# A change to a kernel

A Trainium2 kernel in raw Bass. Each change is traced through the code before it is run; then its result is given, and at the end why.

## The inputs

From the reference program:

~~~python
kernel_name = 'mk_conv_seq_d2_conv_nchw64_d1e6c0'
~~~

The reference program's inputs, by name, type and shape:

~~~text
x: float32 [16, 64, 128, 128]
L0_conv_lpf: float32 [7]
L1_conv_fg_w1: float32 [16, 64]
L1_conv_fg_w2: float32 [64, 16]
L1_conv_q_w: float32 [64, 64]
L1_conv_q_b: float32 [64]
L1_conv_sr1_w: float32 [64, 64, 8, 8]
L1_conv_sr1_b: float32 [64]
L1_conv_ln1_g: float32 [64]
L1_conv_ln1_b: float32 [64]
L1_conv_kv1_w: float32 [64, 128]
L1_conv_kv1_b: float32 [128]
L1_conv_sr2_w: float32 [64, 64, 16, 16]
L1_conv_sr2_b: float32 [64]
L1_conv_ln2_g: float32 [64]
L1_conv_ln2_b: float32 [64]
L1_conv_kv2_w: float32 [64, 128]
L1_conv_kv2_b: float32 [128]
L1_conv_dw_w: float32 [64, 1, 3, 3]
L1_conv_proj_w: float32 [64, 64]
L1_conv_proj_b: float32 [64]
~~~

## The kernel

This version passes the check below. Parts that the changes do not touch are left out, as marked.

~~~python
from contextlib import ExitStack
import numpy as np
import concourse.bass as bass
from concourse import mybir
F32 = mybir.dt.float32
BF16 = mybir.dt.bfloat16
ALU = mybir.AluOpType
ACT = mybir.ActivationFunctionType
AX = mybir.AxisListType
B, C, S = 16, 64, 128
NPIX = S * S
HALF = NPIX // 2
# ... lines 13 to 15 left out
WAITS = 4
ORDER = [*range(33, 65), *range(33), *range(65, 128)]
AHEAD = 2
# ... lines 19 to 23 left out
CUTS = [HALF * i // NP for i in range(NP + 1)]
# ... lines 25 to 38 stand in the diff
    SMALL[_n] = (_off, _w)
# ... lines 40 to 55 stand in the diff
            return ctx.enter_context(nc.sbuf_tensor(name, shape, dt))
# ... lines 57 to 59 left out
        R1 = sb("R1", [128, 10240])
        R2 = sb("R2", [128, 8448])
        Z = sb("Z", [128, C, S])
        R4 = sb("R4", [128, 8448])
        W = sb("Wk", [128, 3072])
        st = sb("st", [128, 80])
        sB = sb("sB", [128, C])
        ones = sb("ones", [64, 128])
# ... lines 68 to 71 left out
        ps = ctx.enter_context(nc.psum_tensor("ps", [128, 8, 512], F32))
        def c(name, rows=128):
            o, w = SMALL[name]
            return cst[0:rows, o:o + w]
# ... lines 76 to 80 left out
        XH = [(R4, R2)[k // 4][:, o:o + 1024].rearrange("p (c w) -> p c w", c=8)
              for k, o in enumerate([0, 1024, 2048, 3072, 4352, 5376, 6400, 7424])]
        RE = R1[:, 0:C * KH].rearrange("p (c k) -> p c k", c=C)
        IM = R1[:, C * KH:2 * C * KH].rearrange("p (c k) -> p c k", c=C)
        MAG = R4[:, 0:66 * C].rearrange("p (k c) -> p k c", c=C)
        GATE = R4[:, 66 * C:132 * C].rearrange("p (k c) -> p k c", c=C)
        MAGT = R2[:, 0:33 * 128]
        HID = R2[:, 33 * 128:33 * 128 + 1152]
# ... lines 89 to 102 stand in the diff
        A1 = [W[:, 512 * i:512 * i + 512].rearrange("p (g k) -> p g k", g=4) for i in range(2)]
        A2 = [W[:, 1024 + 512 * i:1536 + 512 * i].rearrange("p (g k) -> p g k", g=4) for i in range(2)]
        RR = [W[:, 2048 + 512 * i:2560 + 512 * i] for i in range(2)]
        XS, XQ, XN, KK = (R2[0:64, 320 * i:320 * i + 320] for i in range(4))
# ... lines 107 to 124 left out
        MR = [W[0:8, 2560 + 256 * i:2816 + 256 * i].bitcast(BF16) for i in range(2)]
        OR = [W[:, 512 * i:512 * i + 512] for i in range(2)]
# ... lines 127 to 142 stand in the diff
        segs = ((0, 256, "1", VP1, 16), (256, 320, "2", VP2, 8))
# ... lines 144 to 146 left out
        mm, mids, lift, uu = st[:, 52:60], st[:, 46:48], st[:, 48:49], st[:, 10:11]
# ... lines 148 to 198 stand in the diff
            for k in range(STEPS):
# ... lines 200 to 210 left out
        def pool_median(e):
            for _ in range(8):
                yield
            for k in range(STEPS):
# ... lines 215 to 217 left out
                e.wait_ge(md_g, 2 + k)
                if k:
                    e.wait_ge(md_raise, k)
                e.tensor_scalar(lift, gg, FEWER, BIG, ALU.is_lt, ALU.mult).then_inc(md_lift, 1)
                e.wait_ge(md_lift, 2 * k + 1)
                e.tensor_tensor(lift, lift, mid, ALU.add).then_inc(md_lift, 1)
            for _ in range(8):
                yield
            for i in range(9):
                if i < 8:
                    t, xs = tmp[:, 1024 * (i % 2):1024 * (i % 2) + 1024], xc[:, 1024 * i:1024 * i + 1024]
                    e.wait_ge(md_ta, i + 1)
                    e.tensor_tensor(t, t, xs, ALU.add).then_inc(md_tb, 1)
# ... lines 231 to 235 left out
        def dve_median(e, halves):
# ... lines 237 to 292 left out
            for i in range(9):
                if i < 8:
# ... lines 295 to 297 left out
                    e.tensor_scalar(t, xs, hi, BIG, ALU.is_le, ALU.mult).then_inc(md_ta, 1)
# ... lines 299 to 307 left out
            e.tensor_copy(row[:, :], ps[0:1, 7, 384:512]).then_inc(md_g, 1)
            e.wait_ge(md_g, STEPS + 3)
# ... lines 310 to 313 left out
            e.tensor_tensor(v2, P0(1, 64), hi[0:64], ALU.subtract).then_inc(md_g, 1)
            e.tensor_scalar(gg[0:64], gg[0:64], -0.5, 0.5, ALU.mult, ALU.add).then_inc(md_got, 1)
            e.wait_ge(md_got, 2 * STEPS + 3)
            e.tensor_tensor(v2, v2, gg[0:64], ALU.mult).then_inc(md_got, 1)
            e.wait_ge(md_got, 2 * STEPS + 4)
            e.tensor_tensor(q, v2, hi[0:64], ALU.add).then_inc(md_got, 1)
            e.wait_ge(md_got, 2 * STEPS + 5)
            e.tensor_scalar(q, q, -1.0, 0.0, ALU.mult, ALU.max).then_inc(md_got, 1)
            e.wait_ge(md_got, 2 * STEPS + 6)
            e.tensor_scalar(dg, c("ident", 64)[:, 0:64], q, None, ALU.mult).then_inc(md_row, 1)
# ... lines 324 to 326 left out
        def load_next(e, it, half):
            src = (xa, xb)[half][bass.ds(it, 1), :, :, :].rearrange("a c t n -> (a t) c n")
            for t in range(2):
                e.dma_start(xc[64 * t:64 * t + 64, 4096 * half:4096 * half + 4096], src[t, :, :]).then_inc(in_xc[half], 16)
# ... lines 331 to 338 stand in the diff
            g, par, k = u // 2, u % 2, u % 3
# ... lines 340 to 349 left out
        def free_levels(e, g):
# ... lines 351 to 445 stand in the diff
                    op.then_inc(f_ps, 1)
                m = n - 1
                if m >= 0:
# ... lines 449 to 452 left out
                    if m > 1:
# ... lines 454 to 461 stand in the diff
                    e.matmul(pi[:, :, 1:64], lhsT=c("cdft"), rhs=S1[k][:, :, 65:128], start=False, stop=True).then_inc(im_ps, 1)
# ... lines 463 to 543 left out
            b6, b7 = [(xfd, 8)], [(xfa, 8)]
# ... lines 545 to 583 left out
            for half in range(2):
                for i, (s0, s1_, n, vp, w) in enumerate(segs):
                    o, _ = SMALL[f"kv{n}w"]
# ... lines 587 to 616 left out
            def scores(t, w):
                u, s4, g2 = t // 4, t % 4, w % 2
# ... lines 619 to 677 left out
            for t in range(NT + 2):
                u, s4, ahead = t // 4, t % 4, t + AHEAD
# ... lines 680 to 699 left out
        def vector(e):
            med = dve_median(e, [None, in_xc[1]])
# ... lines 702 to 737 stand in the diff
                    k = n % 2
                    e.wait_ge(f_ps, n + 1)
# ... lines 740 to 748 stand in the diff
                    e.wait_ge(im_ps, m + 1)
# ... lines 750 to 752 left out
            for grp in range(9):
# ... lines 754 to 760 stand in the diff
            for n in range(18):
                if n < 16:
                    k, s4 = n % 2, slice(4 * n, 4 * n + 4)
# ... lines 764 to 770 left out
                    e.scalar_tensor_tensor(A2[k][:, :, 0:65], IM[:, s4, :], -1.0, gt[:, s4, 0:65],
                                           ALU.mult, ALU.mult).then_inc(av, 1)
                m = n - 2
                if 0 <= m:
                    slot(1)
                    e.wait_ge(xi_ps, m + 1)
                    e.tensor_tensor(XF[:, :, 4 * m:4 * m + 4].rearrange("p w g -> p g w"),
                                    ps[:, 2 + m % 2, :].rearrange("p (g w) -> p g w", g=4), Z[:, 4 * m:4 * m + 4, :],
                                    ALU.add).then_inc(xf, 1)
# ... lines 780 to 787 left out
            def stage(g, j, bk):
# ... lines 789 to 792 left out
                e.scalar_tensor_tensor(RS[j % 2], ps[:, bk, :], c("qb"), QH[g == 2][:, o:o + 512],
                                       ALU.add, ALU.subtract).then_inc(qr, 1)
# ... lines 795 to 862 left out
            def denominators(t):
# ... lines 864 to 869 left out
                e.tensor_tensor(ON.rearrange("p (a d) -> p a d", a=16), heads[:, :, 0:16],
                                RD[t % 2].unsqueeze(2).to_broadcast([128, 16, 16]), ALU.mult).then_inc(on, 1)
            def project_out(t):
                u, s4 = t // 4, t % 4
                w0 = 2 * (16 * (u // 2) + 4 * s4) + u % 2
# ... lines 875 to 878 left out
                e.tensor_tensor(zo_, ps[:, 6, 0:256].rearrange("p (w c) -> p c w", w=4), zo_, ALU.add).then_inc(zo, 1)
# ... lines 880 to 883 left out
            for t in range(NT + 2):
                u, s4, ahead = t // 4, t % 4, t + AHEAD
# ... lines 886 to 899 left out
        def scalar(e):
            med = act_median(e)
# ... lines 902 to 939 stand in the diff
                        mg = MAG[:, 0:65, 4 * (x - 7):4 * (x + 1)]
                        e.wait_ge(mag, x + 1)
                        e.activation(mg, mg, ACT.Sqrt).then_inc(sqt, 1)
            for grp in range(9):
                if grp % 4 == 3 or grp == 8:
                    k, w = (grp // 4) % 2, 512 if grp < 8 else 128
                    rows, o = 128 if grp < 8 else 32, 512 * (grp // 4)
                    e.wait_ge(h_ps, grp // 4 + 1)
                    e.activation(HID[0:rows, o:o + w], ps[0:rows, k, 0:w], ACT.Gelu).then_inc(gelu, 1)
# ... lines 949 to 954 left out
            for n in range(18):
                m = n - 1
                if 0 <= m < 16:
# ... lines 958 to 960 left out
                    e.activation(RR[m % 2], ps[:, m % 2, :], ACT.Copy).then_inc(rr, 1)
# ... lines 962 to 965 left out
            for grp in range(1, 16, 2):
# ... lines 967 to 970 left out
                e.activation(XFT[:, 4 * grp:4 * grp + 4, :], ps[:, 4 + grp % 4, :].rearrange("p (v h) -> p v h", h=S),
                             ACT.Copy).then_inc(xfa, 1)
# ... lines 973 to 993 left out
            def lay_max(t):
# ... lines 995 to 998 left out
                e.activation(MR[t % 2], pb[0:8, :], ACT.Copy).then_inc(mr, 1)
            for t in range(AHEAD):
                lay_max(t)
            for t in range(NT + 2):
                u, s4 = t // 4, t % 4
                live, prev = t < NT, 0 <= t - 1 < NT
                for w in range(10):
                    if w == 8 and prev:
# ... lines 1007 to 1009 left out
                        e.activation(OR[(t - 1) % 2], ps[:, 7, :], ACT.Copy).then_inc(ou, 1)
# ... lines 1011 to 1017 left out
                    if w == 4 and t >= 2:
# ... lines 1019 to 1021 left out
                        e.activation(OX, ps[:, 6, 0:256], ACT.Copy).then_inc(ox, 1)
                    if (t, w) in STAGES:
                        stage(*STAGES[t, w])
        def gpsimd(e):
            med = pool_median(e)
# ... lines 1027 to 1051 stand in the diff
                    e.tensor_tensor(MAG[:, 0:65, 4 * m:4 * m + 4].rearrange("p k g -> p g k"), SQR[k], SQI[k],
                                    ALU.add).then_inc(mag, 1)
            for grp in range(9):
                slot(1)
            for n in range(18):
                if n < 16:
                    k, s4 = n % 2, slice(4 * n, 4 * n + 4)
# ... lines 1059 to 1064 left out
                    e.tensor_tensor(A2[k][:, :, 65:128], RE[:, s4, 1:64], gt[:, s4, 1:64], ALU.mult).then_inc(ap, 1)
# ... lines 1066 to 1082 left out
            for i, (s0, s1_, n, vp, w) in enumerate(segs):
                dst = (VS[:, 0:256] if n == "1" else VS[:, 256:320]).rearrange("p (a b) -> p a b", a=w)
                for t9 in range(9):
                    dx, dy = t9 // 3, t9 % 3
                    sc = cst[0:64, o9 + 3 * dy + dx:o9 + 3 * dy + dx + 1]
                    part = (XS, XN)[t9 % 2][:, 0:w * w].rearrange("p (a b) -> p a b", a=w) if t9 else dst
                    e.tensor_scalar(part, vp[:, dx:dx + w, dy:dy + w], sc, None, ALU.mult).then_inc(kg, 1)
                    steps += 1
                    if t9:
                        e.wait_ge(kg, steps)
                        e.tensor_tensor(dst, dst, part, ALU.add).then_inc(kg, 1)
# ... lines 1094 to 1098 left out
            for t in range(NT + 2):
                u, s4 = t // 4, t % 4
                live, prev = t < NT, 0 <= t - 1 < NT
                for w in range(10):
                    if (t, w) in STAGES:
                        stage(*STAGES[t, w])
                    if w == 9 and live and u == 7:
                        for k in (2 * s4, 2 * s4 + 1):
                            e.wait_ge(in_xh[k], 16)
                            add_median(e, k)
        def sync(e, it):
            load_next(e, it, 1)
            e.wait_ge(av, 8)
            e.wait_ge(ap, 8)
            e.dma_start(TAP1[:, :, :], sr1w).then_inc(in_w1, 16)
            e.dma_start(TAP2[:, 33:65, :], sr2w[:, 33:65, :]).then_inc(in_w2[1], 16)
            e.wait_ge(av, 16)
            e.wait_ge(ap, 16)
            e.dma_start(TAP2[:, 0:33, :], sr2w[:, 0:33, :]).then_inc(in_w2[0], 16)
            e.dma_start(TAP2[:, 65:128, :], sr2w[:, 65:128, :]).then_inc(in_w2[2], 16)
            load_unit(e, 0)
            load_unit(e, 1)
            def lay_max(t):
                u, s4 = t // 4, t % 4
# ... lines 1123 to 1125 left out
                e.dma_start(QS[u % 3][96:104, :, 512 * s4:512 * s4 + 512],
                            MR[t % 2].unsqueeze(1).to_broadcast([8, 4, 512])).then_inc(in_m[t % 2], 16)
            for t in range(AHEAD):
                lay_max(t)
            for t in range(NT):
                u, s4 = t // 4, t % 4
                if t and t + AHEAD - 1 < NT:
                    lay_max(t + AHEAD - 1)
                if u == 6:
                    if s4 == 0:
                        e.wait_ge(q_ps, 16)
                        e.wait_ge(ql, 16)
# ... lines 1138 to 1152 stand in the diff
            e.dma_start(out[bass.ds(it, 1), :, :].rearrange("a h n -> (a h) n"),
                        Z[:, :, :].rearrange("p c w -> p (c w)")).then_inc(stored, 16)
# ... lines 1155 to 1162 stand in the diff
            e.tensor_copy(selk[:, :, :, :].rearrange("p a b c -> p (a b c)"), R2[0:64, 0:1152])
# ... lines 1164 to 1166 left out
            e.tensor_copy(identb[:, :], c("ident"))
            e.memset(ones[:, :], 1.0).then_inc(vm, 1)
# ... lines 1169 to 1171 left out
        def first_scalar(e):
            e.wait_ge(in_xc[0], 32)
            e.wait_ge(in_xc[1], 32)
            for _ in act_median(e):
                pass
        def first_gpsimd(e):
            e.wait_ge(in_xc[0], 32)
            e.wait_ge(in_xc[1], 32)
# ... lines 1180 to 1186 stand in the diff
        def first_sync(e):
            e.dma_start(cst[:, :], small).then_inc(in_c, 16)
            e.dma_start(R2[0:64, 0:1152], lev).then_inc(in_w1, 16)
            e.dma_start(R2[96:104, 2000:3280], msel).then_inc(in_w2[0], 16)
            load_next(e, B - 2, 0)
# ... lines 1192 to 1198 stand in the diff
            e.wait_ge(in_xc[0], 32)
# ... lines 1200 to 1218 left out
def host_layout(inp):
    g = {k[8:] if k.startswith("L") else k: np.asarray(v) for k, v in inp.items()}
    sm = np.zeros((128, NSMALL), np.float32)
    def put(name, a, r0=0):
        o, w = SMALL[name]
        sm[r0:r0 + a.shape[0], o:o + a.shape[1]] = a
# ... lines 1225 to 1234 left out
    wt = np.where((n[:65] == 0) | (n[:65] == 64), 1.0, 2.0)
    put("edft", np.concatenate([np.cos(ang[0:65, :]) * wt[:, None], -2 * np.sin(ang[1:64, :])], 0) * r)
    put("swap", np.abs(n[:, None] - n[None, :]) == 64)
    put("phalf", (n[:, None] % 64 == n[None, :] % 64) * 0.5)
    lp = np.zeros(1024, np.float32)
# ... lines 1240 to 1257 stand in the diff
        w1[64 * k:64 * k + 64, 16 * k:16 * k + 16] = g["fg_w1"].T
        w2[16 * k:16 * k + 16, 64 * k:64 * k + 64] = g["fg_w2"].T
    put("w1", w1)
    put("w2", np.concatenate([w2] * 4, 0))
    qw = np.zeros((128, 128), np.float32)
# ... lines 1263 to 1270 left out
    put("qb", np.tile(g["q_b"], 2).reshape(128, 1))
# ... lines 1272 to 1278 left out
    put("pb", np.tile(g["proj_b"], (128, 1)))
    def taps(w, k):
        return np.ascontiguousarray(w.reshape(64, 64, k, k // 2, 2).transpose(4, 1, 2, 3, 0).reshape(128, k * k // 2, 64))
    lev = np.zeros((64, 3, 4, 96), np.float32)
    for h in range(4):
        for r, p in enumerate((0, 1, 2, 0, 1, 0)):
            lev[16 * h + np.arange(16), p, h, 16 * r + np.arange(16)] = 1
    msel = np.zeros((8, 4, 320), np.float32)
    for h in range(4):
        msel[2 * h:2 * h + 2, h] = -1
    halves = g["x"].reshape(B, C, 2, 2, HALF // 2)
# ... lines 1290 to 1296 stand in the diff
    nc = _bacc.Bacc("TRN2", target_bir_lowering=False, num_devices=1)
    arrays = host_layout(inputs)
    args = [nc.dram_tensor(k, a.shape, F32, kind="ExternalInput").ap() for k, a in arrays.items()]
    args.append(nc.dram_tensor("out_dram", (B, S, C * S), F32, kind="ExternalOutput").ap())
# ... lines 1301 to 1303 left out
~~~

## The check

Each version is built for the chip and then run in the instruction-level simulator with its race detector on. The run must end, and the outputs must be finite and agree with the reference within bounds. A version can fail by a data race, a semaphore race, a deadlock, NaN or inf, wrong values, a read of memory that it has not written, or a refusal by the build. The simulator fills memory that was never written with NaN and refuses most reads of bytes that still belong to an earlier tile.

## Change 1, to the kernel above

~~~diff
--- before.py
+++ after.py
@@ -25,14 +25,14 @@
 MIDS = [a + int(0.46 * (b - a)) for a, b in zip(CUTS, CUTS[1:])]
 SIGNED = sum(b - m for m, b in zip(MIDS, CUTS[1:]))
 FEWER = float(RANK - SIGNED)
-REMW = np.array([61, 62, 63, 64, 65, 66, 125, 126, 127])
-REMY = np.array([128, 129, 130, 131, 132, 256, 257, 258, 259, 260])
+P = C // 2
+MID = 5
 BIG = 1.0e30
 SMALL = {}
 _off = 0
 for _n, _w in (("ident", 128), ("pair", 128), ("ones64", 64), ("cdft", 128), ("sdft", 128), ("nsdft", 128),
                ("fdft", 128), ("edft", 128), ("swap", 128), ("phalf", 128),
-               ("ut", 266), ("dz", 128), ("d0", 64), ("d1", 64), ("ur", 80), ("w1", 32), ("w2", 128), ("qw", 128), ("qb", 1),
+               ("ut", 266), ("d0", 64), ("d1", 64), ("ur", 80), ("dbd", 96), ("dxr", 128), ("dbz", 96), ("bdm", 80), ("w1", 32), ("w2", 128), ("qw", 128), ("qb", 1),
                ("sr1b", 1), ("sr2b", 1), ("ln1g", 1), ("ln1b", 1), ("ln2g", 1), ("ln2b", 1),
                ("kv1w", 128), ("kv2w", 128), ("k1b", 1), ("v1b", 1), ("k2b", 1), ("v2b", 1),
                ("dw", 9), ("pw", 128), ("pb", 64)):
@@ -40,16 +40,16 @@
     _off += _w
 NSMALL = _off
 SIGNALS = (
-    "up_ps t1 yw_ps yr dn_ps vt tr_ps vv z_ps zz xr rup_ps t1r rup2_ps yrr "
+    "up_ps t1 tm yw_ps yr dn_ps vt tr_ps vv vr z_ps zz xr ru_ps rt rw_ps ry rd_ps rb mw_ps my mb mv_ps mq mz_ps mzz zacc "
     "md_v md_p md_cv md_ca md_g md_lift md_raise md_ta md_tb md_got md_mm md_row md_end "
     "f_ps s1 re_ps im_ps sq im sqi mag sqt mz mt_ps mgt h_ps gelu g_ps sig "
     "av ap inv_ps rr xi_ps xf xt_ps xfd xfa "
     "q_ps qh qr qm ql c1_ps c2_ps kd ka kp kg "
     "mx_ps mx m8 lay_ps mr sc_ps ex va_ps vm vx pv_ps ou den_ps rc on ot_ps ox zb po_ps zo "
-    "in_w1 in_dr in_xc0 in_xc1 in_w20 in_w21 in_w22 in_qs0 in_qs1 in_qs2 in_m0 in_m1 "
+    "in_w1 in_xc0 in_xc1 in_w20 in_w21 in_w22 in_qs0 in_qs1 in_qs2 in_m0 in_m1 "
     "in_xh0 in_xh1 in_xh2 in_xh3 in_xh4 in_xh5 in_xh6 in_xh7 in_c stored"
 ).split()
-def program(nc, xa, xb, lev, msel, xh, small, sr1w, sr2w, restw, out, nb=B):
+def program(nc, xa, xb, lev, msel, xh, small, sr1w, sr2w, out, nb=B):
     ctx = ExitStack()
     with ctx:
         def sb(name, shape, dt=F32):
@@ -89,14 +89,19 @@
         XF = R2[:, 0:S * C].rearrange("p (w c) -> p w c", c=C)
         XFT = R4[:, 0:64 * S].rearrange("p (v h) -> p v h", h=S)
         PB = R1[:, :].rearrange("p (b k n) -> p b k n", b=2, k=10)
-        T1 = [W[:, 266 * i:266 * i + 266] for i in range(2)]
-        Y = [W[:, 532 + 532 * i:1064 + 532 * i].rearrange("p (j n) -> p j n", j=2) for i in range(2)]
-        VT = [W[:, 1596 + 266 * i:1862 + 266 * i] for i in range(2)]
-        YR = [W[0:80, 2128 + 266 * i:2394 + 266 * i] for i in range(2)]
-        T1R = W[0:72, 2660:2926]
-        dr = R4[0:80, 7296:8320].rearrange("p (k n) -> p k n", k=8)
-        XR = [W[:, 2926 + 72 * i:2998 + 72 * i].rearrange("p (g w) -> p g w", g=8) for i in range(2)]
-        V = [R4[:, 4224 + 1536 * i:5760 + 1536 * i].rearrange("p (i g n) -> p i g n", i=3, g=4) for i in range(2)]
+        T1 = [R1[:, 532 * i:532 * i + 532].rearrange("p (h c n) -> p h c n", h=2, c=2) for i in range(2)]
+        Y = [R1[:, 1064 + 1024 * i:2088 + 1024 * i].rearrange("p (j n) -> p j n", j=2) for i in range(2)]
+        VT = [R1[:, 3112 + 512 * i:3624 + 512 * i] for i in range(2)]
+        V = [R1[:, 4136 + 1024 * i:5160 + 1024 * i].rearrange("p (h g n) -> p h g n", h=2, g=4) for i in range(2)]
+        XR = R4[:, 4224:4320].rearrange("p (g w) -> p g w", w=6)
+        T1R = R4[0:96, 4320:4581]
+        YR = R4[0:80, 4581:4842]
+        RB = [R4[:, 4842 + 192 * i:5034 + 192 * i].rearrange("p (h g w) -> p h g w", h=2, w=6) for i in range(2)]
+        T1M = [R4[:, 5226 + 80 * i:5306 + 80 * i].rearrange("p (g y) -> p g y", y=MID) for i in range(2)]
+        YM = R4[:, 5386:5546].rearrange("p (j n) -> p j n", j=2)
+        BD = R4[0:80, 5546:5626].rearrange("p (g y) -> p g y", y=MID)
+        VM = R4[0:80, 5626:5754]
+        ZM = [R4[0:96, 5754 + 128 * i:5882 + 128 * i] for i in range(2)]
         S1 = [W[:, 512 * i:512 * i + 512].rearrange("p (g k) -> p g k", g=4) for i in range(2)]
         SQR = [W[:, 1024 + 260 * i:1284 + 260 * i].rearrange("p (g k) -> p g k", g=4) for i in range(2)]
         SQI = [W[:, 1544 + 260 * i:1804 + 260 * i].rearrange("p (g k) -> p g k", g=4) for i in range(2)]
@@ -127,16 +132,17 @@
         ON = W[:, 1024:1280]
         OX = W[:, 1280:1536]
         RS = [W[:, 1536 + 512 * i:2048 + 512 * i] for i in range(2)]
-        (up_ps, t1, yw_ps, yr, dn_ps, vt, tr_ps, vv, z_ps, zz, xr, rup_ps, t1r, rup2_ps, yrr,
+        (up_ps, t1, tm, yw_ps, yr, dn_ps, vt, tr_ps, vv, vr, z_ps, zz, xr, ru_ps, rt, rw_ps, ry, rd_ps, rb,
+         mw_ps, my, mb, mv_ps, mq, mz_ps, mzz, zacc,
          md_v, md_p, md_cv, md_ca, md_g, md_lift, md_raise, md_ta, md_tb, md_got, md_mm, md_row, md_end,
          f_ps, s1, re_ps, im_ps, sq, im, sqi, mag, sqt, mz, mt_ps, mgt, h_ps, gelu, g_ps, sig,
          av, ap, inv_ps, rr, xi_ps, xf, xt_ps, xfd, xfa,
          q_ps, qh, qr, qm, ql, c1_ps, c2_ps, kd, ka, kp, kg,
          mx_ps, mx, m8, lay_ps, mr, sc_ps, ex, va_ps, vm, vx, pv_ps, ou, den_ps, rc, on, ot_ps, ox, zb, po_ps, zo,
-         in_w1, in_dr, in_xc0, in_xc1, in_w20, in_w21, in_w22, in_qs0, in_qs1, in_qs2, in_m0, in_m1,
+         in_w1, in_xc0, in_xc1, in_w20, in_w21, in_w22, in_qs0, in_qs1, in_qs2, in_m0, in_m1,
          *in_xh, in_c, stored) = signals = [ctx.enter_context(nc.semaphore(n)) for n in SIGNALS]
         in_xc, in_w2, in_qs, in_m = [in_xc0, in_xc1], [in_w20, in_w21, in_w22], [in_qs0, in_qs1, in_qs2], [in_m0, in_m1]
-        ut, dz = c("ut"), c("dz")
+        ut = c("ut")
         NU = 8
         NT = 4 * NU
         o9, _ = SMALL["dw"]
@@ -148,51 +154,52 @@
         m1 = [st[:, 50:54], st[:, 54:58]]
         def P0(n, rows=128):
             return ps[0:rows, 7, 496:496 + n]
-        class MedianPe:
-            asked = 0
-        def pe_median(e, before):
+        class Bank7:
+            def __init__(self):
+                self.reader, self.asked = None, 0
+            def free(self, e):
+                if self.reader:
+                    e.wait_ge(*self.reader)
+            def ask(self):
+                self.asked += 1
+                self.reader = (md_g, self.asked)
+        def pe_median(e, b7):
             for _ in range(8):
                 yield
             e.wait_ge(md_v, 1)
-            before(e)
+            b7.free(e)
             e.matmul(P0(2), lhsT=c("swap"), rhs=pm, start=True, stop=True).then_inc(md_p, 1)
-            MedianPe.asked = 1
+            b7.ask()
             for k in range(STEPS):
                 for i in range(NP):
                     yield
                 e.wait_ge(md_cv, NP * (k + 1))
                 e.wait_ge(md_ca, NP * (k + 1))
-                e.wait_ge(md_g, MedianPe.asked)
-                before(e)
+                b7.free(e)
                 e.matmul(P0(NP), lhsT=c("pair"), rhs=cnt[:, 0:NP], start=True, stop=False)
                 e.matmul(P0(NP), lhsT=c("phalf"), rhs=cnt[:, NP:2 * NP], start=False, stop=True).then_inc(md_p, 1)
-                MedianPe.asked += 1
+                b7.ask()
             for i in range(8):
                 yield
             e.wait_ge(md_cv, NP * STEPS + 8)
-            e.wait_ge(md_g, MedianPe.asked)
-            before(e)
+            b7.free(e)
             e.matmul(P0(8), lhsT=c("pair"), rhs=cnt[:, 0:8], start=True, stop=True).then_inc(md_p, 1)
-            MedianPe.asked += 1
+            b7.ask()
             for i in range(17):
                 yield
             e.wait_ge(md_row, 1)
-            e.wait_ge(md_g, MedianPe.asked)
-            before(e)
+            b7.free(e)
             e.transpose(ps[0:1, 7, 384:512], pm[:, 0:1], c("ident")).then_inc(md_p, 1)
-            MedianPe.asked += 1
+            b7.ask()
             yield
             e.wait_ge(md_row, 2)
-            e.wait_ge(md_g, MedianPe.asked)
-            before(e)
+            b7.free(e)
             e.matmul(P0(1, 64), lhsT=row[0:1, 0:64], rhs=ones[0:1, 0:1], start=True, stop=True).then_inc(md_p, 1)
-            MedianPe.asked += 1
+            b7.ask()
             yield
             e.wait_ge(md_row, 3)
-            e.wait_ge(md_g, MedianPe.asked)
-            before(e)
+            b7.free(e)
             e.matmul(ps[:, 7, 448:512], lhsT=ones[:, :], rhs=dg, start=True, stop=True).then_inc(md_p, 1)
-            MedianPe.asked += 1
         def act_median(e):
             for _ in range(8):
                 yield
@@ -331,8 +338,6 @@
         def load_image(e, it, k):
             xr_ = xh[bass.ds(it, 1), :, :].rearrange("a h n -> (a h) n")
             e.dma_start(XH[k].rearrange("p c w -> p (c w)"), xr_[:, 1024 * k:1024 * k + 1024]).then_inc(in_xh[k], 16)
-        def load_rest(e):
-            e.dma_start(R4[0:80, 7296:8320], restw).then_inc(in_dr, 16)
         def add_median(e, k):
             e.tensor_tensor(XH[k], XH[k], sB[:, 8 * k:8 * k + 8].unsqueeze(2).to_broadcast([128, 8, 128]), ALU.add)
         def load_unit(e, u, a=0, b=24):
@@ -351,95 +356,118 @@
             for u in {1: (0, 1), 3: (2, 3)}.get(g, ()):
                 e.wait_ge(in_qs[u % 3], loaded(u))
         def tensor(e):
-            med = None
-            rests = [0, 0]
-            def bank7(e_):
-                if rests[0]:
-                    e_.wait_ge(t1r, rests[0])
-                if rests[1]:
-                    e_.wait_ge(yrr, rests[1])
-            MedianPe.asked = 0
-            med = pe_median(e, bank7)
+            b7 = Bank7()
+            med = pe_median(e, b7)
             def slot(n):
                 for _ in range(n):
                     next(med, None)
-            def rest_up(r):
-                e.wait_ge(xr, r + 1)
-                e.wait_ge(md_g, MedianPe.asked)
-                if r:
-                    e.wait_ge(yrr, r)
-                e.matmul(ps[0:72, 7, 0:266], lhsT=XR[r % 2].rearrange("p g w -> p (g w)"), rhs=ut,
-                         start=True, stop=True).then_inc(rup_ps, 1)
-                rests[0] = r + 1
-            def rest_up2(r):
-                e.wait_ge(t1r, r + 1)
-                e.matmul(ps[0:80, 7, 0:266], lhsT=c("ur", 72), rhs=T1R, start=True, stop=True).then_inc(rup2_ps, 1)
-                rests[1] = r + 1
-            for n in range(C + 6):
-                if n < C:
+            def rest_up(b):
+                e.wait_ge(xr, b + 1)
+                b7.free(e)
+                e.matmul(ps[0:96, 7, 0:261], lhsT=XR.rearrange("p g w -> p (g w)"), rhs=ut[:, 0:261],
+                         start=True, stop=True).then_inc(ru_ps, 1)
+                b7.reader = (rt, b + 1)
+            def rest_across(b):
+                b7.free(e)
+                e.wait_ge(rt, b + 1)
+                e.matmul(ps[0:80, 7, 0:261], lhsT=c("ur", 96), rhs=T1R, start=True, stop=True).then_inc(rw_ps, 1)
+                b7.reader = (ry, b + 1)
+            def rest_down(b):
+                b7.free(e)
+                e.wait_ge(ry, b + 1)
+                for h in range(2):
+                    op = e.matmul(ps[:, 7, 96 * h:96 * h + 96], lhsT=YR[:, 133 * h:133 * h + 128], rhs=c("dbd", 80),
+                                  start=True, stop=True)
+                op.then_inc(rd_ps, 1)
+                b7.reader = (rb, b + 1)
+            def mid_up(b):
+                b7.free(e)
+                e.wait_ge(tm, 8 * b + 8)
+                for j in range(2):
+                    op = e.matmul(ps[:, 7, 80 * j:80 * j + 80], lhsT=ut[:, 133 * j:133 * j + 128],
+                                  rhs=T1M[b % 2].rearrange("p g y -> p (g y)"), start=True, stop=True)
+                op.then_inc(mw_ps, 1)
+                b7.reader = (my, b + 1)
+            def mid_across(b):
+                b7.free(e)
+                e.wait_ge(my, b + 1)
+                e.wait_ge(mb, b + 1)
+                e.matmul(ps[0:80, 7, 0:128], lhsT=BD.rearrange("p g y -> p (g y)"), rhs=c("dxr", 80), start=True, stop=False)
+                for j in range(2):
+                    op = e.matmul(ps[0:80, 7, 64 * j:64 * j + 64], lhsT=YM[:, j, :], rhs=c(f"d{j}"), start=False, stop=j == 1)
+                op.then_inc(mv_ps, 1)
+                b7.reader = (mq, b + 1)
+            def mid_down(b):
+                b7.free(e)
+                e.wait_ge(mq, b + 1)
+                e.matmul(ps[0:96, 7, 0:128], lhsT=c("dbz", 80), rhs=VM, start=True, stop=True).then_inc(mz_ps, 1)
+                b7.reader = (mzz, b + 1)
+            for n in range(P + 5):
+                if n < P and n % 8 < 3:
+                    (rest_up, rest_across, rest_down)[n % 8](n // 8)
+                if n < P:
                     if n:
                         e.wait_ge(t1, n)
-                    e.matmul(ps[:, 0, 0:266], lhsT=XH[n // 8][:, n % 8, :], rhs=ut, start=True, stop=True).then_inc(up_ps, 1)
-                m = n - 4
-                if 0 <= m < C:
-                    k = m % 2
-                    e.wait_ge(vt, m + 1)
-                    if m:
-                        e.wait_ge(vv, m)
-                    for i in range(3):
-                        op = e.transpose(ps[:, 5, 128 * i:128 * i + 128], VT[k][:, (0, 128, 138)[i]:(128, 256, 266)[i]],
-                                         c("ident"))
-                    op.then_inc(tr_ps, 1)
+                    for i in range(2):
+                        x = XH[n // 4][:, 2 * (n % 4) + i, :]
+                        for j in range(2):
+                            r = slice(64 * j, 64 * j + 64)
+                            op = e.matmul(ps[:, j, 133 * i:133 * i + 133], lhsT=x[r, :], rhs=ut[r, 133 * j:133 * j + 133],
+                                          start=True, stop=True)
+                    op.then_inc(up_ps, 1)
                 m = n - 1
-                if 0 <= m < C:
-                    k = m % 2
-                    if m % 8 == 0:
-                        rest_up(m // 8)
+                if 0 <= m < P:
                     e.wait_ge(t1, m + 1)
                     if m:
                         e.wait_ge(yr, m)
                     for j in range(2):
-                        op = e.matmul(ps[:, 1 + j, 0:266], lhsT=ut[:, 128 * j:128 * j + 128], rhs=T1[k], start=True, stop=True)
+                        r = slice(64 * j, 64 * j + 64)
+                        op = e.matmul(ps[:, 2 + j, :].rearrange("p (c h n) -> p c h n", c=2, h=2),
+                                      lhsT=ut[r, 133 * j:133 * j + 128],
+                                      rhs=T1[m % 2][r].rearrange("p h c n -> p c h n")[:, :, :, 0:128], start=True, stop=True)
                     op.then_inc(yw_ps, 1)
-                    if m % 8 == 0:
-                        rest_up2(m // 8)
-                slot(1 if n >= WAITS else 0)
-                m = n - 5
-                if 0 <= m < C and m % 4 == 3:
-                    vb = (m // 4) % 2
-                    e.wait_ge(vv, m + 1)
-                    if m > 4:
-                        e.wait_ge(zz, m // 4)
-                    for j in range(4):
-                        o = slice(64 * (j % 2), 64 * (j % 2) + 64)
-                        op = e.matmul(ps[o, 6, :], lhsT=c(f"d{j}") if j < 2 else dz[:, o], rhs=V[vb][:, min(j, 2), :, :],
-                                      start=j < 2, stop=j > 1)
+                slot(1 if n > 1 else 0)
+                m = n - 2
+                if 0 <= m < P:
+                    e.wait_ge(yr, m + 1)
+                    if m:
+                        e.wait_ge(vt, m)
+                    for j in range(2):
+                        op = e.matmul(ps[64 * j:64 * j + 64, 4, :], lhsT=c(f"d{j}"), rhs=Y[m % 2][:, j, :],
+                                      start=True, stop=True)
+                    op.then_inc(dn_ps, 1)
+                m = n - 4
+                if 0 <= m < P and m % 2:
+                    gq = m // 2
+                    e.wait_ge(vr, m + 1)
+                    if gq:
+                        e.wait_ge(zz, gq)
+                    for j in range(2):
+                        op = e.matmul(ps[64 * j:64 * j + 64, 6, :], lhsT=c(f"d{j}"), rhs=V[gq % 2][:, j, :, :],
+                                      start=True, stop=True)
                     op.then_inc(z_ps, 1)
-                m = n - 2
-                if 0 <= m < C:
-                    k, r, x = m % 2, m // 8, m % 2
-                    e.wait_ge(yr, m + 1)
-                    e.wait_ge(yrr, r + 1)
-                    if m > 1:
-                        e.wait_ge(vt, m - 1)
-                    for j in range(2):
-                        o = slice(64 * j, 64 * j + 64)
-                        e.matmul(ps[o, 3 + x, 0:266], lhsT=c(f"d{j}"), rhs=Y[k][:, j, :], start=True, stop=False)
-                    for j in range(2):
-                        o = slice(64 * j, 64 * j + 64)
-                        op = e.matmul(ps[o, 3 + x, 0:266], lhsT=dr[:, m % 8, o], rhs=YR[r % 2], start=False, stop=True)
-                    op.then_inc(dn_ps, 1)
-                slot(1 if n % 6 == 0 and n >= WAITS else 0)
+                m = n - 3
+                if 0 <= m < P:
+                    e.wait_ge(vt, m + 1)
+                    if m:
+                        e.wait_ge(vv, m)
+                    for i in range(4):
+                        op = e.transpose(ps[:, 5, 128 * i:128 * i + 128], VT[m % 2][:, 128 * i:128 * i + 128], c("ident"))
+                    op.then_inc(tr_ps, 1)
+                if n >= 8 and n % 8 < 3:
+                    (mid_up, mid_across, mid_down)[n % 8](n // 8 - 1)
+                slot(1 if n > 1 else 0)
             for n in range(17):
                 slot(1)
                 if n < 16:
                     k = n % 2
                     e.wait_ge(zz, n + 1)
+                    e.wait_ge(zacc, 96 * (n // 4 + 1))
                     if n > 1:
                         e.wait_ge(s1, n - 1)
                     else:
-                        e.wait_ge(t1, C)
-                        e.wait_ge(yr, C)
+                        e.wait_ge(t1, P)
+                        e.wait_ge(yr, P)
                     for i in range(4):
                         op = e.matmul(ps[:, k, 128 * i:128 * i + 128], lhsT=Z[:, 4 * n + i, :], rhs=c("fdft"),
                                       start=True, stop=True)
@@ -454,8 +482,8 @@
                         e.wait_ge(sq, m - 1)
                         e.wait_ge(im, m - 1)
                     else:
-                        e.wait_ge(vt, C)
-                        e.wait_ge(vv, C)
+                        e.wait_ge(vt, P)
+                        e.wait_ge(vv, P)
                     e.matmul(pr, lhsT=c("cdft"), rhs=S1[k][:, :, 0:65], start=True, stop=False)
                     e.matmul(pr[:, :, 1:64], lhsT=c("sdft"), rhs=S1[k][:, :, 65:128], start=False, stop=True).then_inc(re_ps, 1)
                     e.matmul(pi, lhsT=c("nsdft"), rhs=S1[k][:, :, 0:65], start=True, stop=False)
@@ -702,36 +730,48 @@
             def slot(n):
                 for _ in range(n):
                     next(med, None)
-            for n in range(C + 6):
+            for n in range(P + 5):
+                slot(1 if n > 1 else 0)
+                if n < P and n % 8 == 0:
+                    b = n // 8
+                    e.wait_ge(ru_ps, b + 1)
+                    if b:
+                        e.wait_ge(rw_ps, b)
+                    e.tensor_copy(T1R, ps[0:96, 7, 0:261]).then_inc(rt, 1)
+                if n < P and n % 8 == 2:
+                    b = n // 8
+                    e.wait_ge(rd_ps, b + 1)
+                    if b > 1:
+                        e.wait_ge(vr, 8 * b - 8)
+                    e.tensor_copy(RB[b % 2].rearrange("p h g w -> p (h g w)"), ps[:, 7, 0:192]).then_inc(rb, 1)
+                m = n - 2
+                if 0 <= m < P:
+                    e.wait_ge(dn_ps, m + 1)
+                    if m > 1:
+                        e.wait_ge(tr_ps, m - 1)
+                    e.tensor_copy(VT[m % 2], ps[:, 4, :]).then_inc(vt, 1)
                 m = n - 4
-                if 0 <= m < C:
-                    vb = (m // 4) % 2
-                    e.wait_ge(tr_ps, m + 1)
-                    if m > 7 and m % 4 == 0:
-                        e.wait_ge(z_ps, m // 4 - 1)
-                    e.tensor_copy(V[vb][:, :, m % 4, :], ps[:, 5, 0:384].rearrange("p (i n) -> p i n", i=3)).then_inc(vv, 1)
-                m = n - 1
-                if 0 <= m < C and m % 8 == 0:
-                    r = m // 8
-                    e.wait_ge(rup_ps, r + 1)
-                    if r:
-                        e.wait_ge(rup2_ps, r)
-                    e.tensor_copy(T1R, ps[0:72, 7, 0:266]).then_inc(t1r, 1)
-                slot(1 if n >= WAITS else 0)
-                m = n - 5
-                if 0 <= m < C and m % 4 == 3:
-                    gq = m // 4
+                if 0 <= m < P and m % 2:
+                    gq = m // 2
                     e.wait_ge(z_ps, gq + 1)
                     if gq == 0:
                         e.wait_ge(stored, 16)
                     e.tensor_copy(Z[:, 4 * gq:4 * gq + 4, :], ps[:, 6, :].rearrange("p (g w) -> p g w", g=4)).then_inc(zz, 1)
-                m = n - 2
-                if 0 <= m < C:
-                    e.wait_ge(dn_ps, m + 1)
-                    if m > 1:
-                        e.wait_ge(tr_ps, m - 1)
-                    e.tensor_copy(VT[m % 2], ps[:, 3 + m % 2, 0:266]).then_inc(vt, 1)
-                slot(1 if n % 6 == 0 and n >= WAITS else 0)
+                m = n - 3
+                if 0 <= m < P:
+                    gq, o = m // 2, 2 * (m % 2)
+                    e.wait_ge(tr_ps, m + 1)
+                    if gq > 1:
+                        e.wait_ge(z_ps, gq - 1)
+                    e.tensor_copy(V[gq % 2][:, :, o:o + 2, :],
+                                  ps[:, 5, :].rearrange("p (c h n) -> p h c n", c=2, h=2)).then_inc(vv, 1)
+                if n >= 8 and n % 8 == 1:
+                    b = n // 8 - 1
+                    e.wait_ge(mv_ps, b + 1)
+                    if b:
+                        e.wait_ge(mz_ps, b)
+                    e.tensor_copy(VM, ps[0:80, 7, 0:128]).then_inc(mq, 1)
+                slot(1 if n > 1 else 0)
             for n in range(17):
                 slot(1)
                 if n < 16:
@@ -740,9 +780,7 @@
                     if n > 1:
                         e.wait_ge(im_ps, n - 1)
                     elif n == 0:
-                        e.wait_ge(yw_ps, C)
-                        e.wait_ge(dn_ps, C)
-                        e.wait_ge(tr_ps, C)
+                        e.wait_ge(z_ps, 16)
                     e.tensor_copy(S1[k], ps[:, k, :].rearrange("p (g k) -> p g k", g=4)).then_inc(s1, 1)
                 m = n - 1
                 if m >= 0:
@@ -754,7 +792,7 @@
                 np_ = 4 if grp < 8 else 1
                 e.wait_ge(mt_ps, grp + 1)
                 if grp == 0:
-                    e.wait_ge(xr, 8)
+                    e.wait_ge(xr, 4)
                 e.tensor_copy(MAGT[:, 512 * grp:512 * grp + 128 * np_], ps[:, 5 + grp % 2, 0:128 * np_]).then_inc(mgt, 1)
             for grp in range(9):
                 slot(1)
@@ -902,38 +940,51 @@
             def slot(n):
                 for _ in range(n):
                     next(med, None)
-            for n in range(C + 6):
-                if n < C:
+            for n in range(P + 5):
+                if n < P and n % 8 == 1:
+                    b = n // 8
+                    e.wait_ge(rw_ps, b + 1)
+                    if b:
+                        e.wait_ge(rd_ps, b)
+                        e.wait_ge(mb, b)
+                    e.activation(YR, ps[0:80, 7, 0:261], ACT.Relu, scale=4.0).then_inc(ry, 1)
+                if n < P:
                     e.wait_ge(up_ps, n + 1)
                     if n > 1:
                         e.wait_ge(yw_ps, n - 1)
-                    e.activation(T1[n % 2], ps[:, 0, 0:266], ACT.Copy).then_inc(t1, 1)
+                        e.wait_ge(tm, n - 1)
+                    e.activation(T1[n % 2].rearrange("p h c n -> p h (c n)"), ps[:, 0:2, 0:266], ACT.Copy).then_inc(t1, 1)
                 m = n - 1
-                if 0 <= m < C:
+                if 0 <= m < P:
                     e.wait_ge(yw_ps, m + 1)
                     if m > 1:
                         e.wait_ge(dn_ps, m - 1)
-                    e.activation(Y[m % 2], ps[:, 1:3, 0:266], ACT.Relu, scale=4.0).then_inc(yr, 1)
-                    if m % 8 == 0:
-                        r = m // 8
-                        e.wait_ge(rup2_ps, r + 1)
-                        if r > 1:
-                            e.wait_ge(dn_ps, 8 * r - 8)
-                        e.activation(YR[r % 2], ps[0:80, 7, 0:266], ACT.Relu, scale=4.0).then_inc(yrr, 1)
-                slot(1 if n >= WAITS else 0)
-                slot(1 if n % 6 == 0 and n >= WAITS else 0)
+                    e.activation(Y[m % 2], ps[:, 2:4, :], ACT.Relu, scale=4.0).then_inc(yr, 1)
+                slot(1 if n > 1 else 0)
+                if n >= 8 and n % 8 == 0:
+                    b = n // 8 - 1
+                    e.wait_ge(mw_ps, b + 1)
+                    if b:
+                        e.wait_ge(mv_ps, b)
+                    e.activation(YM.rearrange("p j n -> p (j n)"), ps[:, 7, 0:160], ACT.Relu, scale=4.0).then_inc(my, 1)
+                if n >= 8 and n % 8 == 2:
+                    b = n // 8 - 1
+                    e.wait_ge(mz_ps, b + 1)
+                    if b > 1:
+                        e.wait_ge(zacc, 96 * (b - 1))
+                    e.activation(ZM[b % 2], ps[0:96, 7, 0:128], ACT.Copy).then_inc(mzz, 1)
+                slot(1 if n > 1 else 0)
             for n in range(17):
                 slot(1)
                 m = n - 1
                 if m >= 0:
                     pr = ps[:, 2 + m % 2, 0:260].rearrange("p (g k) -> p g k", g=4)
                     e.wait_ge(re_ps, m + 1)
+                    if m == 0:
+                        e.wait_ge(tm, P)
                     e.activation(RE[:, 4 * m:4 * m + 4, :], pr, ACT.Copy)
                     if m > 1:
                         e.wait_ge(mag, m - 1)
-                    else:
-                        e.wait_ge(dn_ps, C)
-                        e.wait_ge(tr_ps, C)
                     e.activation(SQR[m % 2], pr, ACT.Square).then_inc(sq, 1)
                 for x in ([m - 1] if m < 15 else [m - 1, m]) if m > 0 else []:
                     if x % 8 == 7:
@@ -1027,25 +1078,52 @@
             def slot(n):
                 for _ in range(n):
                     next(med, None)
-            for n in range(C + 6):
-                if n % 8 == 0 and n < C:
-                    r = n // 8
-                    if r > 1:
-                        e.wait_ge(rup_ps, r - 1)
-                    for w0, w1, o in ((61, 67, 0), (125, 128, 6)):
-                        op = e.tensor_copy(XR[r % 2][:, :, o:o + w1 - w0], XH[r][:, :, w0:w1])
-                    op.then_inc(xr, 1)
-                slot(1 if n >= WAITS else 0)
-                slot(1 if n % 6 == 0 and n >= WAITS else 0)
+            def gather(b):
+                if b:
+                    e.wait_ge(ru_ps, b)
+                for i in range(2):
+                    op = e.tensor_copy(XR[:, 8 * i:8 * i + 8, :], XH[2 * b + i][:, :, 61:67])
+                op.then_inc(xr, 1)
+            gather(0)
+            for n in range(P + 5):
+                if n < P:
+                    b, o = n // 8, 2 * (n % 8)
+                    e.wait_ge(t1, n + 1)
+                    if b > 1 and o == 0:
+                        e.wait_ge(mw_ps, b - 1)
+                    e.tensor_tensor(T1M[b % 2][:, o:o + 2, :], T1[n % 2][:, 0, :, 128:133], T1[n % 2][:, 1, :, 128:133],
+                                    ALU.add).then_inc(tm, 1)
+                    if o == 14 and b < 3:
+                        gather(b + 1)
+                slot(1 if n > 1 else 0)
+                if n < P and n % 8 == 2:
+                    b = n // 8
+                    e.wait_ge(ry, b + 1)
+                    if b:
+                        e.wait_ge(mv_ps, b)
+                    e.tensor_tensor(BD, c("bdm", 80).rearrange("p (g y) -> p g y", y=MID),
+                                    YR[:, 128:133].unsqueeze(1).to_broadcast([80, 16, MID]), ALU.mult).then_inc(mb, 1)
+                m = n - 3
+                if 0 <= m < P:
+                    gq, o, b = m // 2, 2 * (m % 2), m // 8
+                    e.wait_ge(vv, m + 1)
+                    e.wait_ge(rb, b + 1)
+                    part = V[gq % 2][:, :, o:o + 2, 61:67]
+                    e.tensor_tensor(part, part, RB[b % 2][:, :, 2 * (m % 8):2 * (m % 8) + 2, :], ALU.add).then_inc(vr, 1)
+                if n >= 12 and n % 8 == 4:
+                    b = n // 8 - 1
+                    e.wait_ge(mzz, b + 1)
+                    e.wait_ge(zz, 4 * b + 4)
+                    for z in range(6):
+                        e.dma_start(Z[61 + z:62 + z, 16 * b:16 * b + 16, :], ZM[b % 2][16 * z:16 * z + 16, :],
+                                    accum_op=ALU.add).then_inc(zacc, 16)
+                slot(1 if n > 1 else 0)
             for n in range(17):
                 slot(1)
                 m = n - 1
                 if m >= 0:
                     k = m % 2
                     e.wait_ge(im, m + 1)
-                    if m < 2:
-                        e.wait_ge(dn_ps, C)
-                        e.wait_ge(tr_ps, C)
                     e.tensor_tensor(SQI[k], IM[:, 4 * m:4 * m + 4, :], IM[:, 4 * m:4 * m + 4, :], ALU.mult).then_inc(sqi, 1)
                     e.wait_ge(sqi, m + 1)
                     e.wait_ge(sq, m + 1)
@@ -1138,15 +1216,12 @@
                         e.wait_ge(sc_ps, 240)
                     for k in (2 * s4, 2 * s4 + 1):
                         load_image(e, it, k)
-                    if s4 == 3:
-                        load_rest(e)
                 if u == 7 and s4 == 0:
                     e.wait_ge(sc_ps, 280)
                     load_next(e, it, 0)
                 for v, t0 in LOADS.items():
                     if t0 <= t < t0 + 4:
                         load_unit(e, v, 6 * (t - t0), 6 * (t - t0) + 6)
-            e.wait_ge(in_dr, 16)
             e.wait_ge(in_xc[0], 32)
             e.wait_ge(zo, NT)
             e.sem_clear(stored)
@@ -1155,8 +1230,7 @@
         def first_tensor(e):
             e.wait_ge(in_c, 16)
             e.wait_ge(vm, 1)
-            MedianPe.asked = 0
-            for _ in pe_median(e, lambda e_: None):
+            for _ in pe_median(e, Bank7()):
                 pass
         def first_vector(e):
             e.wait_ge(in_w1, 16)
@@ -1180,7 +1254,6 @@
             for _ in pool_median(e):
                 pass
             e.wait_ge(md_end, 1)
-            e.wait_ge(in_dr, 16)
             for k in range(8):
                 e.wait_ge(in_xh[k], 16)
                 add_median(e, k)
@@ -1192,7 +1265,6 @@
             load_next(e, B - 1, 1)
             for k in range(8):
                 load_image(e, B - 1, k)
-            load_rest(e)
             e.wait_ge(md_end, 1)
             e.sem_clear(in_xc[0])
             load_next(e, B - 1, 0)
@@ -1240,18 +1312,16 @@
     lp[512:519] = g["lpf"]
     rows = np.arange(261)[:, None]
     d = lp[512 + 6 - rows + 2 * n[None, :]]
+    up = lp[512 + np.arange(261)[None, :] - 2 * n[:, None]]
     put("d0", d[0:128, 0:64])
-    put("d1", d[128:256, 64:128])
-    up = lp[512 + np.arange(261)[None, :] - 2 * n[:, None]]
-    ur = np.zeros((72, 80), np.float32)
-    dr = np.zeros((80, 8, 128), np.float32)
-    halves = (n[None, :] < 64) == (REMY[:, None] < 200)
-    for k in range(8):
-        ur[9 * k:9 * k + 9, 10 * k:10 * k + 10] = up[np.ix_(REMW, REMY)]
-        dr[10 * k:10 * k + 10, k] = np.where(halves, d[REMY], np.float32(0))
-    put("ur", ur[:, 0:80])
-    put("ut", np.concatenate([up[:, 0:256], up[:, REMY]], 1))
-    put("dz", np.where(halves, d[REMY], np.float32(0)), 118)
+    put("d1", d[133:261, 64:128])
+    put("ut", np.concatenate([up, up[:, 128:133]], 1))
+    eye = np.eye(16, dtype=np.float32)
+    put("ur", np.kron(eye, up[61:67, 128:133]))
+    put("dbd", np.kron(eye, d[128:133, 61:67]))
+    put("dxr", np.tile(d[128:133], (16, 1)))
+    put("dbz", np.einsum("ce,yz->cyze", eye, d[128:133, 61:67]).reshape(80, 96))
+    put("bdm", np.kron(eye, np.ones((5, 5), np.float32)))
     w1 = np.zeros((128, 32), np.float32)
     w2 = np.zeros((32, 128), np.float32)
     for k in range(2):
@@ -1290,7 +1360,7 @@
     return {"xa_in": np.ascontiguousarray(np.roll(halves, -2, 0)[:, :, :, 0]), "xb_in": np.ascontiguousarray(np.roll(halves, -1, 0)[:, :, :, 1]), "lev_in": lev.reshape(64, 1152),
             "msel_in": msel.reshape(8, 1280),
             "xh_in": np.ascontiguousarray(np.roll(g["x"], -1, 0).transpose(0, 2, 1, 3)).reshape(B, S, C * S), "small_in": sm, "sr1_in": taps(g["sr1_w"], 8),
-            "sr2_in": taps(g["sr2_w"], 16), "rest_in": dr.reshape(80, 1024)}
+            "sr2_in": taps(g["sr2_w"], 16)}
 def kernel(**inputs):
     import concourse.bacc as _bacc
     from concourse.bass_utils import run_bass_kernel_spmd as _run
~~~

### Trace

1. Hunks in order.
   - Constants: REMW/REMY go; P = 32 and MID = 5 arrive. SMALL gains dbd, dxr, dbz, bdm.
   - Semaphores: rest and mid signals plus zacc are added; in_dr goes.
   - Views: T1, Y, VT, V move to R1 0..6184; XR, T1R, YR, RB, T1M, YM, BD, VM, ZM sit in R4 4224..6010.
   - Median on tensor: a `Bank7` object holds one reader of bank 7.
   - Front loops of tensor, vector, scalar, gpsimd are rewritten for channel pairs, with six accumulating DMAs per block of 16 channels. vector calls its first `slot` at the top of the trip.
   - sync, first_* and host_layout drop rest_in and build new matrices.

2. Is the halving right? `up` is nonzero for 0 <= r-2n <= 6. Inputs 0..63 reach outputs 0..132, inputs 64..127 reach 128..260. ut columns 133:266 are 133..260 then 128..132, so both banks keep the overlap at 128:133, and T1M adds the two. Outputs 0..127 need only rows 0..63, and 133..260 only rows 64..127. d1 = d[133:261, 64:128] matches. Rows 128..132 touch outputs 61..66, the slices used for XR, RB and Z.

3. Do the kron matrices match? ur is [96,80], dbd [80,96], bdm [80,80], dxr [80,128], and dbz has rows (c y) and columns (z c). ZM rows 16z..16z+15 are the 16 channels of row 61+z. The widths equal the SMALL entries.

4. Row tiles in PSUM: `up` with r = 0:64 writes bank 0 and r = 64:128 bank 1; `yw` uses banks 2 and 3. Different row tiles stay in different banks, as the Trainium skill's PSUM page requires. The column halves of banks 4 and 6 use disjoint partitions.

5. Does R1 reuse hold? scalar writes RE after `re_ps` and `wait_ge(tm, P)`, so gpsimd's T1 reads are done. IM overlaps V from 4160, but re_ps/im_ps follow tensor's waits on vr. XH lies in R4 0..4096 and R2 4352..8448, clear of the new R4 views. Placement of xc and tmp is left out.

6. Bank 7 under `Bank7`. At n=8 tensor runs `rest_up(1)`, which sets `b7.reader = (rt, 2)`. Then come up(8), yw(7), and the first slot of n=8. If that slot holds a median matmul, `b7.free(e)` waits rt >= 2. vector at n=8 first runs `slot(1 if n > 1 else 0)` and only afterwards `wait_ge(ru_ps, 2)` and the copy with `then_inc(rt, 1)`. Question: can vector's slot wait on the median matmul of tensor's same slot?

7. Slot numbers. New slots are 2(n-2)+1 and 2(n-2)+2. First slots at n=8, 16, 24 are 13, 29, 45; at n=10, 18, 26 they are 17, 33, 49, where tensor has `reader = (rb, b+1)` and vector again copies RB after its slot. pe_median asks first in slot 9, then in 9 + NP*(k+1). NP's value is left out; 1, 2, 4 all hit 13, 8 hits 17, 3 and 6 hit 33, 5 hits 29. Only a value such as 7 misses.

8. When does vector answer an ask? The body of dve_median is left out, but the passing version bounds it. There, through n=24, tensor and vector ran 21 + 4 = 25 slots. At n=25 tensor's rest_up waited `md_g, MedianPe.asked`, while vector's t1r copy, before its slot 26, waited `rup_ps`. With NP of 1, 2, 4 or 8, slot 25 is an ask, so vector must already have answered inside slot 25 or it would have hung. For 3, 5, 6 the ask slots 15 and 34 at n=17 and n=33 say the same. So an ask in slot s is answered by vector no later than its own slot s, which therefore contains the wait on md_p.

9. Apply this with NP = 4. Tensor's slot 13 holds the matmul for k=0 and waits rt >= 2. vector in slot 13 (or earlier) waits the md_p which that matmul gives, and its rt increment comes later in program order. The rt >= 2 wait has no other source: rt is incremented only there. Tensor waits on vector and vector on tensor. In the earlier order t1r came before the slot, so the cycle did not exist. For NP = 8 the same cycle closes through rb at slot 17.

10. scalar's readers of bank 7 (ry, my, mzz) are all signalled before the slot in which tensor might next use the bank, and vector's mq precedes its second slot. Only rt and rb lie behind a slot.

11. zacc. Block b's six DMAs each add 16. scalar for b=2 waits `zacc, 96`, while block 1's DMAs may already be in flight: their issue waits only mzz 2 and zz 8. Tensor's n=0 wait of 96 is similar. The Trainium skill's DMA page says increments of a later DMA can fill such a count. ZM or Z could then be used before block 0 lands on some schedules, a semaphore race at a later place than step 9.

12. The accumulate target [1,16,128] against a [16,128] source has equal element counts; the Trainium skill does not say whether shapes must agree. SWDGE is required for accumulation, and gpsimd issues it.

13. Weighing: the arithmetic and storage close. The bank 7 cycle between tensor's median slot and vector's rt or rb copy is met first, on every schedule, for nearly every NP. The shared zacc count stands second. The forecast is a hang, with residual doubt from the unseen NP, STEPS and dve_median body.

Verdict before the run: it deadlocks (chance of passing: 23 in 100).

### Result

The version deadlocked.

~~~text
DeadlockException: Deadlock detected!
simulate(): machine quiescent with 16 timeline(s) still parked — deadlock:
  Core 0: PE waits for DVE, DVE waits for PE.
  The program has branches, so an instruction said to be still to come may never run.
  Core 0: PE is stuck at I-6195 (Matmult, kernel.py:179): rb (Sem118) is 2 and must be >= 3. DVE I-3795 (TensorCopy, kernel.py:746) adds 1 on each pass of its loop, and DVE is stuck in that loop at I-4095; 3 more instructions would add to it.
  Core 0: DVE is stuck at I-4095 (TensorReduce, kernel.py:282): md_p (Sem128) is 8 and must be >= 9. PE I-5861 (Matmult, kernel.py:171) adds 1 on each pass of its loop, and PE is stuck in that loop at I-6195; 30 more instructions would add to it.
  Core 0: PL is stuck at I-1690 (EventSemaphore, just before kernel.py:228): md_g (Sem131) is 8 and must be >= 9. DVE I-3827 (TensorCopy, kernel.py:257) adds 1 on each pass of its loop, and DVE is stuck in that loop at I-4095; 29 more instructions would add to it.
  Core 0: SP is stuck at I-1169 (EventSemaphore, just before kernel.py:1191): av (S
~~~

## Trying a fix

Steps 6 and 7 found this: at n=18, slot 33, PE's `b7.free(e)` needs `rb` 3 while DVE, inside its slot, needs `md_p` 9; its `RB` copy follows. Both bank 7 copies must precede vector's slot. Step 11's `zacc` slip is mended by ordering the blocks.

~~~diff
--- before.py
+++ after.py
@@ -732,5 +732,4 @@
                     next(med, None)
             for n in range(P + 5):
-                slot(1 if n > 1 else 0)
                 if n < P and n % 8 == 0:
                     b = n // 8
@@ -745,4 +744,5 @@
                         e.wait_ge(vr, 8 * b - 8)
                     e.tensor_copy(RB[b % 2].rearrange("p h g w -> p (h g w)"), ps[:, 7, 0:192]).then_inc(rb, 1)
+                slot(1 if n > 1 else 0)
                 m = n - 2
                 if 0 <= m < P:
@@ -1115,4 +1115,6 @@
                     e.wait_ge(mzz, b + 1)
                     e.wait_ge(zz, 4 * b + 4)
+                    if b:
+                        e.wait_ge(zacc, 96 * b)
                     for z in range(6):
                         e.dma_start(Z[61 + z:62 + z, 16 * b:16 * b + 16, :], ZM[b % 2][16 * z:16 * z + 16, :],
~~~

`rt` and `rb` now come before the slot in which tensor may wait for them, and they need only tensor work issued before that slot. Slot counts stay equal. The added `zacc` wait counts only DMAs already issued, so it closes no cycle, and it orders each block's increments after those that earlier waits count. The remaining risk is a race over regions placed in left-out lines, or a value error hidden by the hang. Chance of passing: 77 in 100.

The patched version failed with a semaphore race.

~~~text
SemaphoreRace: Pool (I-10121) drains, which waits for semaphore $126 zacc to reach 768, the software DGE's count for the DMAs it queued on it, but the semaphore is at 384 after being decremented or cleared without a dma_reset: on hardware Pool is still waiting (dma_reset the semaphore before clearing it).
~~~

### A second try, on top of the first

The deadlock of the first try is gone; its patch held, and a fault that it hid now shows. `zacc` is raised only by the accumulating DMAs of `gpsimd`: four blocks of six DMAs at 16 each, 384 in one pass of the image loop. The message has the software DGE's count at 768, two passes, while the semaphore stands at 384. So `zacc` is put back to zero between passes, likely by left-out lines that clear the signals, and the DGE's own count is not. Pool's drain then waits for a value that one pass cannot reach. The change brought this in with `accum_op=ALU.add` DMAs on `zacc`, which only the software DGE can run. The repair has to reset the DGE's count on Pool after all 384 have arrived and before the clear; the end of `gpsimd` meets both.

~~~diff
--- before.py
+++ after.py
@@ -1187,4 +1187,6 @@
                             e.wait_ge(in_xh[k], 16)
                             add_median(e, k)
+            e.wait_ge(zacc, 384)
+            e.dma_reset(range(zacc.num, zacc.num + 1))
         def sync(e, it):
             load_next(e, it, 1)
~~~

Each pass would end with the software DGE's count for `zacc` reset, so the next drain no longer expects 768. The wait before the reset is already due by then and closes no cycle. The main risk is the call itself: the message names `dma_reset`, but no printed line shows its argument, and a range of semaphore numbers is an assumption. The clear must also come after Pool's last line, in lines left out. Chance of passing: 60 in 100.

The patched version passed the check.

The pass confirms that moving vector's slot below the `T1R` and `RB` copies ends the deadlock and that `dma_reset` on Pool ends the drain's complaint; the patched version was not run on a chip. The patch cures both and keeps the change. The first try said that the two copies need only tensor work. From block 2 on, the `RB` copy also waits for `vr`, which `gpsimd` raises in an earlier trip, so no cycle closes through it. That the clear stands in left-out lines after Pool's last line was a guess. The added `zacc` wait was never tested alone; it gives up overlap between the blocks' accumulating DMAs.

## Why change 1 failed

The rule comes from the code: each engine meets its waits in program order, so a bank's reader must release it before the slot that waits for the partner's next matmul. Before the change, vector copied T1R above its slot. The cycle would hang a chip too (not run), since the Trainium skill lists an unsatisfiable set of semaphore waits as a cause of hangs.

The second rule comes from the simulator's message: clearing a semaphore does not reset the software DGE's count for it, so where Pool queues DMAs on it again in a later pass, have Pool run `dma_reset` first. Before the change, none of the printed `gpsimd` lines issued a DMA.

The trace in hindsight. The forecast of a hang was right. Steps 6, 7 and 9 decided it, and what they state of the cycle holds. Step 9 worked NP = 4, slot 13 and `rt` as its example; the run met the cycle at `rb`, which fits "3 and 6 hit 33" of step 7 with NP = 3. Steps 7 and 8 rested on left-out lines, the NP value and the `dve_median` body. The result settles that vector's step waits on md_p.

Step 11's second fault, the shared `zacc` count, was reported by no run. It holds by the code: block 1's increments are ordered neither after the wait for 96 nor after block 0's increments. The patched version adds `e.wait_ge(zacc, 96 * b)` before each later block. The trace did not foresee that clearing `zacc` between passes leaves the software DGE's own count behind, which the first try uncovered.

To carry over. When a slot that resumes an interleaved generator is moved, or its partner waits on a stored reader of a shared PSUM bank, number the slots on both engines. Then check that the reader's releasing copy stands before the slot that waits for the partner's matmul. Where a change adds software DGE DMAs whose semaphore is later cleared, check also that the semaphore gets a `dma_reset` before the clear.
